# A change to a kernel

A Trainium2 kernel in raw Bass. Each change is traced through the code before it is run; then its result is given, and at the end why.

## The inputs

From the reference program:

~~~python
kernel_name = 'mk_perceiver_d1_seqx_r4_7af2ab'
~~~

The reference program's inputs, by name, type and shape:

~~~text
x: float32 [2, 256, 512]
ctx_1024: float32 [2, 4096, 256]
mask_BxS2_bf1: bool [2, 4096]
L0_xattn_Wq: float32 [512, 2048]
L0_xattn_Wk: float32 [256, 1024]
L0_xattn_Wv: float32 [256, 1024]
L0_xattn_Wo: float32 [2048, 512]
L0_attn_q_w: float32 [512, 512]
L0_attn_q_b: float32 [512]
L0_attn_k_w: float32 [512, 512]
L0_attn_k_b: float32 [512]
L0_attn_v_w: float32 [512, 512]
L0_attn_v_b: float32 [512]
L0_attn_o_w: float32 [512, 512]
L0_attn_o_b: float32 [512]
L0_ffn_gate_w: float32 [512, 8]
L0_ffn_w1: float32 [8, 512, 2048]
L0_ffn_b1: float32 [8, 2048]
L0_ffn_w2: float32 [8, 2048, 512]
L0_ffn_b2: float32 [8, 512]
L0_ffn_wd: float32 [8, 512, 32]
L0_ffn_wu: float32 [8, 32, 512]
L0_ffn_sw1: float32 [512, 2048]
L0_ffn_sb1: float32 [2048]
L0_ffn_sw2: float32 [2048, 512]
L0_ffn_sb2: float32 [512]
L0_ffn_swd: float32 [512, 32]
L0_ffn_swu: float32 [32, 512]
~~~

## The kernel

This version passes the check below. Parts that the changes do not touch are left out, as marked.

~~~python
import concourse.bass as bass
from concourse import mybir
from contextlib import ExitStack
F32 = mybir.dt.float32
F32R = mybir.dt.float32r
BF16 = mybir.dt.bfloat16
U8 = mybir.dt.uint8
U32 = mybir.dt.uint32
ACT = mybir.ActivationFunctionType
ALU = mybir.AluOpType
AX = mybir.AxisListType
P = 128
BANK = 512
B, TQ, D = 2, 256, 512
TT = B * TQ // P
RT = TQ // P
KC = D // P
# ... lines 18 to 28 left out
    def sb(self, name, shape, dt=F32):
        return self.ctx.enter_context(self.nc.sbuf_tensor(f"{self.tag}_{name}", shape, dt))
# ... lines 31 to 34 left out
class Chain:
    def __init__(self, eng, sem):
        self.eng, self.sem, self.n = eng, sem, 0
    def link(self, ins):
        self.n += 1
        ins.then_inc(self.sem, 1)
        self.eng.wait_ge(self.sem, self.n)
# ... lines 42 to 71 left out
    at = i * KC // RT * D + c % (KC // RT) * D
# ... lines 73 to 78 left out
def queries(nc, x, wq, ctx_in, q_dram, X, ident, prob):
# ... lines 80 to 82 left out
    with ExitStack() as ctx:
        t = Tensors(nc, ctx, "qry")
        ln = ln_scratch(t)
        xn = t.sb("xn", [P, TT, D])
        xh, xl = t.sb("xh", [P, KC, B * TQ], F32R), t.sb("xl", [P, KC, B * TQ], F32R)
# ... lines 88 to 91 left out
        x_ld, ident_ok, var_ready, root_ready, xn_ready = (t.sem(n) for n in ("x_ld", "ident_ok", "var_ready", "root_ready", "xn_ready"))
        xT_ps, xT_hi, xT_lo, w_hi, w_lo, q_ps, q_done, chain, ctx_ld = (
            t.sem(n) for n in ("xT_ps", "xT_hi", "xT_lo", "w_hi", "w_lo", "q_ps", "q_done", "chain", "ctx_ld"))
# ... lines 95 to 116 left out
        def _(v):
            ch = Chain(v, chain)
# ... lines 119 to 181 left out
def cross(nc, ctx_in, mask, wk, wv, wo, q_dram, v_dram, attn_w, X, ident, prob):
# ... lines 183 to 208 left out
        at = b * PER_BATCH + FIRST + (QT if b else 0)
# ... lines 210 to 218 left out
    with ExitStack() as ctx:
# ... lines 220 to 375 left out
        def _(pool):
# ... lines 377 to 379 left out
            def output_low(u):
                pool.wait_ge(s["w_hi"], wo_count(u))
                nc.gpsimd.tensor_tensor(wol[:, :, :], wo_sb[:, :, :], woh[:, :, :].bitcast(F32), ALU.subtract).then_inc(s["w_lo"], 1)
            def keys_low(u):
                pool.wait_ge(s["w_hi"], wk_count(u))
                nc.gpsimd.tensor_tensor(wl[:, :, :], wf[:, :, :], wh[:, :, :].bitcast(F32), ALU.subtract).then_inc(s["w_lo"], 1)
            def mask_bias(b):
                pool.wait_ge(s["mask_ld"], (b + 1) * 32)
                for n in range(MASKS):
                    k = S // MASKS
                    nc.gpsimd.tensor_scalar(maskb[:, n * k:(n + 1) * k], mask_u8[n // 2][:, n % 2 * k:(n % 2 + 1) * k],
                                            1.0, -NEG, ALU.subtract, ALU.mult).then_inc(s["mask_ok"], 1)
# ... lines 392 to 429 left out
        def _(act):
# ... lines 431 to 436 left out
            def pt_high(u, k):
# ... lines 438 to 440 left out
                act.activation(pth[:, k % PT, :], tp[k % PT][:, :], ACT.Copy).then_inc(s["pt_hi"], 1)
            def values_high(u, n):
# ... lines 443 to 445 left out
                act.activation(vh[:, n % VR, :, :], vraw[:, :, :], ACT.Copy).then_inc(s["v_hi"], 1)
            def keys_high(R, n, op):
                act.wait_ge(s["ring_full"], R + (k_at(n, op) + 1))
                act.activation(kh[:, n % KR, :], ring[k_at(n, op) % RING][:, :], ACT.Copy).then_inc(s["keys_hi"], 1)
            def keys_weight_high(u):
                act.wait_ge(s["wk_ld"], u * 16 + 16)
                act.activation(wh[:, :, :], wf[:, :, :], ACT.Copy).then_inc(s["w_hi"], 1)
            def query_high(u, R):
                act.wait_ge(s["q_ld"], u * 16 + 16)
                act.wait_ge(s["ring_full"], R)
                act.activation(qh[:, :, :], qf[:, :, :], ACT.Copy).then_inc(s["q_hi"], 1)
            def output_weight_high(u, done):
                act.wait_ge(s["wo_ld"], u * 16 + 16)
                act.wait_ge(s["ring_full"], done)
                act.activation(woh[:, :, :], wo_sb[:, :, :], ACT.Copy).then_inc(s["w_hi"], 1)
            def output_high(u):
                act.wait_ge(s["pv_done"], u * SCH + SCH)
                act.activation(oh, ov[:, :], ACT.Copy).then_inc(s["o_hi"], 1)
            def context_high(b, n, c):
                at = first_op(b) + ctx_at(n, c)
                act.wait_ge(s["ring_full"], first_base(b) + at + 1)
                act.activation(ctxh[:, c, n * BANK:(n + 1) * BANK], ring[at % RING][:, :], ACT.Copy).then_inc(s["keys_hi"], 1)
            def values_weight_high(b, quad):
# ... lines 469 to 471 left out
                act.activation(kh[:, quad * CC:(quad + 1) * CC, :], wv_raw(quad), ACT.Copy).then_inc(s["q_hi"], 1)
# ... lines 473 to 551 left out
        def _(v):
            def pt_low(u, k):
                v.wait_ge(s["pt_hi"], u * SCH + (k + 1))
                v.tensor_tensor(ptl[:, k % PT, :], tp[k % PT][:, :], pth[:, k % PT, :].bitcast(F32), ALU.subtract).then_inc(s["pt_lo"], 1)
            def keys_low(b, R, u, n, op):
                v.wait_ge(s["keys_hi"], k_count(b, u, n))
                v.tensor_tensor(kl[:, n % KR, :], ring[k_at(n, op) % RING][:, :], kh[:, n % KR, :].bitcast(F32), ALU.subtract).then_inc(s["ring_free"], 1)
            def scores_out(R, n, t, op):
                at = s_at(n, t, op)
                v.wait_ge(s["ring_full"], R + (at + 1))
                v.sem_inc(s["scores_seen"], 1)
                v.tensor_tensor_reduce(probs(t, n * BANK, (n + 1) * BANK), ring[at % RING][:, :], maskb[:, n * BANK:(n + 1) * BANK],
                                       op0=ALU.add, op1=ALU.max, scale=1.0, scalar=NEG, accum_out=mx[:, t, n:n + 1]).then_inc(s["ring_free"], 1)
            def maxima(R, op):
                v.wait_ge(s["ring_free"], R + (s_at(SB - 1, QT - 1, op) + 1))
                v.tensor_reduce(nmax[:, :], mx[:, :, :], op=ALU.max, axis=AX.X, negate=True).then_inc(s["max_ready"], 1)
            def inverse(u):
                v.wait_ge(s["p_ready"], u * (QT * SB) + QT * SB)
                v.tensor_reduce(rinv[:, :], rs[:, :, :], op=ALU.add, axis=AX.X).then_inc(s["inv_chain"], 1)
# ... lines 571 to 573 left out
                v.tensor_scalar(rinv[:, :], rinv[:, :], anyv[:, 0:1], None, ALU.mult).then_inc(s["inv_chain"], 1)
            def residual(b, R, at, t, u):
                if t == 0:
                    v.wait_ge(s["inv_chain"], u * 3 + 3)
                if t >= RT:
                    v.wait_ge(s["ring_free"], R + (at - RT + 1))
                v.wait_ge(s["ring_full"], R + (at + 1))
                w = X[:, b * RT + t % RT, :]
                v.scalar_tensor_tensor(w, ring[at % RING][:, :], rinv[:, t:t + 1], w, ALU.mult, ALU.add).then_inc(s["ring_free"], 1)
            def output_low(u):
                v.wait_ge(s["o_hi"], u + 1)
                v.tensor_tensor(ol, ov[:, :], oh.bitcast(F32), ALU.subtract).then_inc(s["o_lo"], 1)
            def query_low(b, u):
                v.wait_ge(s["q_hi"], q_count(b, u))
                v.tensor_tensor(ql[:, :, :], qf[:, :, :], qh[:, :, :].bitcast(F32), ALU.subtract).then_inc(s["q_lo"], 1)
            def context_low(b, n, c):
                at = first_op(b) + ctx_at(n, c)
                v.wait_ge(s["keys_hi"], ctx_count(b, n, c))
                v.tensor_tensor(ctxl[:, c, n * BANK:(n + 1) * BANK], ring[at % RING][:, :],
                                ctxh[:, c, n * BANK:(n + 1) * BANK].bitcast(F32), ALU.subtract).then_inc(s["ring_free"], 1)
            def values_weight_low(b, quad):
                v.wait_ge(s["q_hi"], wv_count(b, quad))
                v.tensor_tensor(kl[:, quad * CC:(quad + 1) * CC, :], wv_raw(quad), kh[:, quad * CC:(quad + 1) * CC, :].bitcast(F32),
                                ALU.subtract).then_inc(s["q_lo"], 1)
# ... lines 598 to 603 left out
            def any_valid(b):
                v.wait_ge(s["mask_ok"], (b + 1) * MASKS)
                for n in range(SB):
                    v.tensor_reduce(anyp[:, n:n + 1], maskb[:, n * BANK:(n + 1) * BANK], op=ALU.max, axis=AX.X).then_inc(s["any_chain"], 1)
                v.wait_ge(s["any_chain"], b * (SB + 2) + SB)
                v.tensor_reduce(anyv[:, :], anyp[:, :], op=ALU.max, axis=AX.X).then_inc(s["any_chain"], 1)
# ... lines 610 to 612 left out
            def first_part(b):
                u = b * HKV - 1
                R = first_base(b)
# ... lines 616 to 688 left out
        def _(pe):
# ... lines 690 to 726 left out
            def score(R, n, t, op):
# ... lines 728 to 731 left out
                rows = slice(t % RT * P, (t % RT + 1) * P)
# ... lines 733 to 819 left out
def selfattn(nc, a, X, ident, prob):
# ... lines 821 to 825 left out
    with ExitStack() as ctx:
        t = Tensors(nc, ctx, "att")
        ln = ln_scratch(t)
        xn = t.sb("xn", [P, TT, D])
        xh, xl = t.sb("xh", [P, KC, B * TQ], F32R), t.sb("xl", [P, KC, B * TQ], F32R)
# ... lines 831 to 847 left out
        bank = [t.ps(f"bank{i}") for i in range(8)]
        s_ps = (bank[0:1], bank[1:3])
        t_ps = (bank[3:4], bank[4:6])
# ... lines 851 to 861 left out
        def _(sp):
# ... lines 863 to 865 left out
            for i, n in enumerate(("v", "o")):
                sp.dma_start(vo_bias[:, i, :], a[f"L0_attn_{n}_b"].rearrange("(o d) -> o d", o=1).to_broadcast([P, D])).then_inc(s["vo_ld"], 16)
        @block.gpsimd
        def _(pool):
# ... lines 870 to 876 left out
            pool.wait_ge(s["xn_ready"], 1)
            nc.gpsimd.tensor_tensor(X[:, :, :], X[:, :, :], vo_bias[:, 1:2, :].to_broadcast([P, TT, D]), ALU.add).then_inc(s["xb_ok"], 1)
            def keys(n, it):
                nc.gpsimd.tensor_copy(ks[it][:, :], kT[:, bass.ds(n, 1), it * P:(it + 1) * P].rearrange("p o j -> p (o j)")).then_inc(s["ks_ok"], 1)
            def values(n, it, first):
                if not first:
                    pool.wait_ge(s["o_ps"], n * RT + (it - 1))
                    pool.sem_inc(s["pool_seen"], 1)
                nc.gpsimd.tensor_copy(vs[it][:, :, :], V[:, bass.ds(n, 1), 0:it + 1, :].rearrange("p o r j -> p (o r) j")).then_inc(s["vs_ok"], 1)
            def normalise(n, it):
                for hs, done in parts(n, it)[:1]:
                    pool.wait_ge(s["inv_ok"], done)
                    pool.sem_inc(s["pool_seen"], 1)
                    w = sc[it][:, hs, :]
                    nc.gpsimd.tensor_tensor(w, w, rsum[it][:, hs].unsqueeze(2).to_broadcast([P, HC // (it + 1), (it + 1) * P]), ALU.mult).then_inc(s["norm_ok"], 1)
# ... lines 892 to 910 left out
        def _(v):
            ch = Chain(v, s["chain"])
            def weight(i):
                w, c = i // KC, i % KC
                if w < 3:
                    v.wait_ge(s["wT_hi"], i + 1)
                    v.tensor_tensor(wTl[w][:, c, :], bank[i % 4][:, :], wTh[w][:, c, :].bitcast(F32), ALU.subtract).then_inc(s["wT_ok"], 1)
# ... lines 918 to 921 left out
            v.engine_nop().then_inc(s["xn_ready"], 1)
# ... lines 923 to 926 left out
            for c in range(KC):
                v.wait_ge(s["xT_hi"], c + 1)
                v.tensor_tensor(xl[:, c, :], bank[4 + c][:, :], xh[:, c, :].bitcast(F32), ALU.subtract).then_inc(s["xT_lo"], 1)
            v.wait_ge(s["bias_ok"], 1)
            v.wait_ge(s["consts"], 3)
# ... lines 932 to 940 left out
            def scores(n, it):
                J = (it + 1) * P
                for j, (hs, done) in enumerate(parts(n, it)):
                    v.wait_ge(s["s_ps"], done)
                    v.sem_inc(s["s_seen"], 1)
# ... lines 946 to 951 left out
                    v.tensor_scalar(nmax[it][:, hs], mx[it][:, hs], -1.0, None, ALU.mult).then_inc(s["max_ok"], 1)
            def inverse(n, it):
# ... lines 954 to 956 left out
                if it == 1:
                    v.wait_ge(s["inv_ok"], done)
                    w = sc[it][:, hs, :]
                    v.tensor_tensor(w, w, rsum[it][:, hs].unsqueeze(2).to_broadcast([P, HC // 2, 2 * P]), ALU.mult).then_inc(s["norm2_ok"], 1)
# ... lines 961 to 982 left out
            for i in range(TT):
                v.wait_ge(s["v_ps"], i + 1)
                v.tensor_tensor(V.rearrange("p (b c) r n -> p b r c n", b=B)[:, i // RT, i % RT], bank[4 + i][:, :].rearrange("p (c n) -> p c n", c=KC),
                                vo_bias[:, 0, :].rearrange("p (c n) -> p c n", c=KC), ALU.add).then_inc(s["v_ok"], 1)
# ... lines 987 to 992 left out
            for i in range(TT):
                v.wait_ge(s["out_ps"], i + 1)
                v.tensor_tensor(X[:, i, :], X[:, i, :], bank[i][:, :], ALU.add).then_inc(s["out_ok"], 1)
        @block.scalar
        def _(act):
            act.activation(ln["table"][:, :], ident[:, 0:1], ACT.Sqrt)
            act.wait_ge(s["var_ready"], 1)
            act.activation(ln["root"][:, :], ln["veps"][:, :], ACT.Sqrt).then_inc(s["root_ready"], 1)
            def weight(i):
                act.wait_ge(s["wT_ps"], i + 1)
                act.activation(wTh[i // KC][:, i % KC, :], bank[i % 4][:, :], ACT.Copy).then_inc(s["wT_hi"], 1)
            for i in range(2 * KC):
                weight(i)
            for c in range(KC):
                act.wait_ge(s["xT_ps"], c + 1)
                act.activation(xh[:, c, :], bank[4 + c][:, :], ACT.Copy).then_inc(s["xT_hi"], 1)
# ... lines 1009 to 1022 left out
            def turned(n, it):
                for j in range(it + 1):
                    act.wait_ge(s["t_ps"], n * BANKS + (it + j + 1))
                    act.activation(cT[it][:, j, :], t_ps[it][j][:, :], ACT.Copy).then_inc(s["cT_ok"], 1)
# ... lines 1027 to 1037 left out
        def _(pe):
# ... lines 1039 to 1050 left out
            pe.matmul(bank[4][:, 0:2 * KC], bias_rows[:, :], ident[0:2 * KC, 0:2 * KC], start=True, stop=True).then_inc(s["bias_ps"], 1)
            pe.wait_ge(s["xn_ready"], 1)
            pe.wait_ge(s["bias_ok"], 1)
            for c in range(KC):
                for i in range(TT):
                    m = pe.transpose(bank[4 + c][:, i * P:(i + 1) * P], xn[:, i, c * P:(c + 1) * P], ident[:, :])
                m.then_inc(s["xT_ps"], 1)
            pe.wait_ge(s["xT_lo"], KC)
# ... lines 1059 to 1075 left out
            def transposes(n, it, first):
# ... lines 1077 to 1079 left out
                for j in range(it + 1):
# ... lines 1081 to 1084 left out
                    m.then_inc(s["t_ps"], 1)
# ... lines 1086 to 1106 left out
            for i in range(TT):
                pe.wait_ge(s["k_ok"], i + 1)
                for n, (y, wt, c) in enumerate((y, wt, c) for y, wt in ((xl, wTh), (xh, wTl), (xh, wTh)) for c in range(KC)):
# ... lines 1110 to 1114 left out
            with pe.Fori(2, N - 1) as n:
                steps(n, False, False, False)
            steps(N - 1, False, False, True)
            values(N - 1, 1, False)
            for i in range(TT):
                pe.wait_ge(s["o_ok"], (i // RT + 1) * (U // B))
# ... lines 1121 to 1127 stand in the diff
    F = 4 * D
    FC = F // P
    R = 32
    STRIDE = 1024
    SB1 = E * KC
    PG = 4
# ... lines 1134 to 1139 stand in the diff
        w2_1 = t.sb("w2_1", [P, FC, D])
# ... lines 1141 to 1147 stand in the diff
        lg = t.sb("lg", [P, TT, E])
        small = t.sb("small", [P, TT])
        top, topp = t.sb("top", [P, TT, 8]), t.sb("topp", [P, TT, 8])
        topi, topf = t.sb("topi", [P, TT, 8], U32), t.sb("topf", [P, TT, 8])
        onehot = t.sb("onehot", [P, TT, K, E])
        cnt = t.sb("cnt", [P, TT, K, E])
        ids = t.sb("ids", [P, TT, K])
        tri, all1 = t.sb("tri", [P, P]), t.sb("all1", [P, P])
# ... lines 1156 to 1170 stand in the diff
        with ExitStack() as first:
            f = Tensors(nc, first, "sh")
            xn = f.sb("xn", [P, TT, D])
            xnT = f.sb("xnT", [P, KC, B * TQ])
            xTh, xTl = f.sb("xTh", [P, KC, B * TQ], F32R), f.sb("xTl", [P, KC, B * TQ], F32R)
            s1h, s1l = ([f.sb(f"{n}{i}", [P, KC, P], F32R) for i in range(2)] for n in ("s1h", "s1l"))
            s2h, s2l = ([f.sb(f"{n}{i}", [P, D], F32R) for i in range(2)] for n in ("s2h", "s2l"))
# ... lines 1178 to 1181 left out
        lgT = rows[0:E, 0, :]
        rS = bufT[0:R, 0, :, :].rearrange("p c n -> p (c n)")[:, 0:B * TQ]
        second = ctx.enter_context(ExitStack())
        f = Tensors(nc, second, "ex")
# ... lines 1186 to 1193 stand in the diff
            sp.dma_start(gate[:, :, :], a["L0_ffn_gate_w"].rearrange("(c p) e -> p c e", p=P)).then_inc(s["gate_ld"], 16)
            for g in range(FC // PG):
                w = slice(g * PG * P, (g + 1) * PG * P)
                sp.dma_start(w1[1][:, :, w], a["L0_ffn_sw1"][:, w].rearrange("(c p) n -> p c n", p=P)).then_inc(sw_ld[min(g, 2)], 16)
# ... lines 1198 to 1201 left out
            def expert_loads(e, i):
                for c in range(KC):
                    sp.dma_start(w1[i][:, c, :], a["L0_ffn_w1"][bass.ds(e, 1), c * P:(c + 1) * P, :].rearrange("o p n -> (o p) n")).then_inc(w1_ld[i], 16)
                sp.dma_start(wd[i][:, :, :], a["L0_ffn_wd"][bass.ds(e, 1), :, :].rearrange("o (c p) r -> p (o c) r", p=P)).then_inc(ad_ld[i], 16)
                sp.dma_start(wu[i][:, :], a["L0_ffn_wu"][bass.ds(e, 1), :, :].rearrange("o r n -> (o r) n")).then_inc(ad_ld[i], 16)
            def expert_loads2(e, i):
# ... lines 1208 to 1217 stand in the diff
            expert_loads(1, 1)
            expert_loads2(1, 1)
            with sp.Fori(0, (E - 2) // 2) as m:
                for q in range(2):
                    e = m * 2 + q
# ... lines 1223 to 1228 stand in the diff
            sp.wait_ge(s["stored"], TT * 16)
# ... lines 1230 to 1248 stand in the diff
            ln_vector(v, ch, X, xn, ln, s["root_ready"], s["var_ready"])
            v.engine_nop().then_inc(s["xn_ready"], 1)
            for c in range(KC):
                v.wait_ge(s["xT_ok"], c + 1)
                v.tensor_tensor(xTl[:, c, :], bank[c][:, :], xTh[:, c, :].bitcast(F32), ALU.subtract).then_inc(s["xT_lo"], 1)
            v.wait_ge(s["bT_ps"], 2)
            v.tensor_copy(b1_cols[:, :], bank[7][:, 0:P]).then_inc(s["bT_ok"], 1)
            v.tensor_copy(b_cols[:, :], bank[7][:, P:P + SB1 + FC]).then_inc(s["bT_ok"], 1)
            def first_low(n, q):
                v.wait_ge(s["s1_hi"], n + 1)
                v.tensor_tensor(s1l[q][:, :, :], w1[1][:, :, bass.ds(n * P, P)], s1h[q][:, :, :].bitcast(F32), ALU.subtract).then_inc(s["s1_lo"], 1)
            def second_low(n, q):
                v.wait_ge(s["s2_hi"], n + 1)
                v.tensor_tensor(s2l[q][:, :], w2[1][:, bass.ds(n, 1), :].rearrange("p o n -> p (o n)"), s2h[q][:, :].bitcast(F32), ALU.subtract).then_inc(s["s2_lo"], 1)
            def shared(n, q, left):
                v.wait_ge(s["sh_hi"], n + 1)
                v.tensor_tensor(hl[q][:, :], hf[q][:, :], hh[q][:, :].bitcast(F32), ALU.subtract).then_inc(s["sh_lo"], 1)
                if left > 2:
                    first_low(n + 2, q)
                if left > 1:
                    second_low(n + 1, 1 - q)
            first_low(0, 0)
            v.wait_ge(s["lgT_ps"], 1)
# ... lines 1272 to 1278 stand in the diff
            ch.link(v.tensor_tensor(lg[:, :, :], lg[:, :, :], small[:, :].unsqueeze(2).to_broadcast([P, TT, E]), ALU.subtract))
            ch.link(v.tensor_scalar(lg[:, :, :], lg[:, :, :], LOWEST, None, ALU.max))
            for i in range(TT):
                v.max(top[:, i, :], lg[:, i, :]).then_inc(s["chain"], 1)
            ch.n += TT
            v.wait_ge(s["chain"], ch.n)
# ... lines 1285 to 1287 left out
            ch.link(v.tensor_copy(topf[:, :, :], topi[:, :, :]))
            for i in range(TT):
                for k in range(K):
                    v.tensor_scalar(onehot[:, i, k, :], iota8[:, :], topf[:, i, k:k + 1], None, ALU.is_equal).then_inc(s["oh_ok"], 1)
# ... lines 1292 to 1294 left out
            ch.link(v.tensor_reduce(small[:, :], prob[:, :, :], op=ALU.add, axis=AX.X))
            ch.link(v.reciprocal(small[:, :], small[:, :]))
            ch.link(v.tensor_tensor(topp[:, :, :], topp[:, :, :], small[:, :].unsqueeze(2).to_broadcast([P, TT, 8]), ALU.mult))
            v.wait_ge(s["cnt_ps"], 1)
            ch.link(v.tensor_tensor(cnt[:, :, :, :].rearrange("p i k e -> p (i k e)"), bank[7][:, 0:TT * K * E],
                                    onehot[:, :, :, :].rearrange("p i k e -> p (i k e)"), ALU.mult))
            v.wait_ge(s["oh_ok"], TT * K)
# ... lines 1302 to 1331 stand in the diff
            v.wait_ge(s["rows_ok"], K)
            def turned(e):
# ... lines 1334 to 1368 stand in the diff
            r = s["rows_ld"]
            act.dma_start(b1_rows[:, :], a["L0_ffn_b1"].rearrange("e (c p) -> (e c) p", p=P)).then_inc(r, 16)
            act.dma_start(b_rows[0:SB1, :], a["L0_ffn_b2"].rearrange("e (c p) -> (e c) p", p=P)).then_inc(r, 16)
            act.dma_start(b_rows[SB1:SB1 + FC, :], a["L0_ffn_sb1"].rearrange("(c p) -> c p", p=P)).then_inc(r, 16)
            act.dma_start(sb2[:, :], a["L0_ffn_sb2"].rearrange("(o d) -> o d", o=1).to_broadcast([P, D])).then_inc(r, 16)
            act.wait_ge(s["var_ready"], 1)
            act.activation(ln["root"][:, :], ln["veps"][:, :], ACT.Sqrt).then_inc(s["root_ready"], 1)
            for c in range(KC):
                act.wait_ge(s["xT_ps"], c + 1)
                act.activation(xTh[:, c, :], bank[c][:, :], ACT.Copy)
                act.activation(xnT[:, c, :], bank[c][:, :], ACT.Copy).then_inc(s["xT_ok"], 1)
            def first_high(n, q, early):
                if not early:
                    act.wait_ge(s["sh_ps"], n - 1)
                act.activation(s1h[q][:, :, :], w1[1][:, :, bass.ds(n * P, P)], ACT.Copy).then_inc(s["s1_hi"], 1)
            def second_high(n, q, early):
                if not early:
                    act.wait_ge(s["s2_ps"], n - 1)
                act.activation(s2h[q][:, :], w2[1][:, bass.ds(n, 1), :].rearrange("p o n -> p (o n)"), ACT.Copy).then_inc(s["s2_hi"], 1)
            def shared(n, q, early, left):
# ... lines 1389 to 1391 left out
                act.activation(hf[q][:, :], h_ps[q][:, :], ACT.Gelu, bias=b_cols[:, bass.ds(SB1 + n, 1)]).then_inc(s["sh_ok"], 1)
# ... lines 1393 to 1395 left out
                act.activation(hh[q][:, :], hf[q][:, :], ACT.Copy).then_inc(s["sh_hi"], 1)
                if left > 2:
                    first_high(n + 2, q, False)
                if left > 1:
                    second_high(n + 1, 1 - q, n == 0 if early else False)
# ... lines 1401 to 1407 left out
            act.activation(topp[:, :, :], top[:, :, :], ACT.Exp).then_inc(s["exp_ok"], 1)
            act.wait_ge(s["bT_ok"], 2)
            for n in range(6):
                if n == 2:
                    act.wait_ge(sw_ld[1], 32)
                shared(n, n % 2, n < 2, FC - n)
# ... lines 1414 to 1459 stand in the diff
            for c in range(KC):
                for i in range(TT):
                    m = pe.transpose(bank[c][:, i * P:(i + 1) * P], xn[:, i, c * P:(c + 1) * P], ident[:, :])
                m.then_inc(s["xT_ps"], 1)
            pe.wait_ge(s["rows_ld"], 64)
            pe.transpose(bank[7][:, 0:P], b1_rows[:, :], ident[:, :]).then_inc(s["bT_ps"], 1)
            pe.transpose(bank[7][:, P:P + SB1 + FC], b_rows[:, :], ident[0:SB1 + FC, 0:SB1 + FC]).then_inc(s["bT_ps"], 1)
            pe.wait_ge(s["xT_ok"], KC)
            pe.wait_ge(s["gate_ld"], 16)
            for c in range(KC):
                m = pe.matmul(bank[6][0:E, :], gate[:, c, :], xnT[:, c, :], start=c == 0, stop=c == KC - 1)
            m.then_inc(s["lgT_ps"], 1)
            def shared_hidden(n, q, early=False):
                pe.wait_ge(s["s1_lo"], n + 1)
                if not early:
                    pe.wait_ge(s["sh_ok"], n - 1)
                for i, (w, y, c) in enumerate((w, y, c) for w, y in ((s1l, xTh), (s1h, xTl), (s1h, xTh)) for c in range(KC)):
                    m = pe.matmul(h_ps[q][:, :], w[q][:, c, :], y[:, c, :], start=i == 0, stop=i == 3 * KC - 1)
# ... lines 1478 to 1485 left out
            def id_rows(k):
                for i in range(TT):
                    m = pe.matmul(bank[7][:, i * P:(i + 1) * P], ids[:, i, k:k + 1].to_broadcast([P, P]), ident[:, :], start=True, stop=True)
                m.then_inc(s["rows_ps"], 1)
            pe.wait_ge(s["xT_lo"], KC)
            shared_hidden(0, 0, True)
            pe.wait_ge(s["bT_ok"], 2)
            pe.wait_ge(s["lgT_ok"], 1)
            for i in range(TT):
                m = pe.transpose(bank[7][:, LG_AT + i * E:LG_AT + (i + 1) * E], rows[0:E, 0, i * P:(i + 1) * P], ident[0:E, 0:E])
            m.then_inc(s["lg_ps"], 1)
            shared_hidden(1, 1, True)
            pe.wait_ge(s["sad_ld"], 48)
            for c in range(KC):
                m = pe.matmul(bank[6][0:R, :], wd[1][:, c, :], xnT[:, c, :], start=c == 0, stop=c == KC - 1)
            m.then_inc(s["sr_ps"], 1)
# ... lines 1502 to 1508 stand in the diff
                    m = pe.matmul(bank[7][:, i * K * E:(i + 1) * K * E], (tri if q == i else all1)[:, :], onehot[:, q, :, :].rearrange("p k e -> p (k e)"),
                                  start=q == 0, stop=q == i)
            m.then_inc(s["cnt_ps"], 1)
            for n in range(2, 6):
# ... lines 1513 to 1519 stand in the diff
                    id_rows(1)
            with pe.Fori(3, FC // 2 - 1) as m:
                for q in range(2):
                    shared_hidden(m * 2 + (q + 1), 1 - q)
                    shared_out(m * 2 + q, q)
            shared_hidden(FC - 1, 1)
            shared_out(FC - 2, 0)
            shared_out(FC - 1, 1)
# ... lines 1528 to 1564 stand in the diff
                    for q in range(2):
                        fc = 2 * n + q
                        for c in range(KC):
                            m = pe.matmul(h_ps[n % 2][:, q * SL:(q + 1) * SL], w1[i][:, c, fc * P:(fc + 1) * P], bufT[:, i, c, :], start=c == 0, stop=c == KC - 1)
                    m.then_inc(s["h_ps"], 1)
                for n in range(4):
                    layer1(n)
                if not first:
# ... lines 1573 to 1590 stand in the diff
                    if c % 2 == 0 and not first:
                        pe.wait_ge(s["y_ok"], e * 2 + c // 2 - 1)
                    o = y_ps[c // 2][:, c % 2 * SL:(c % 2 + 1) * SL]
                    for n in range(FC):
                        pe.matmul(o, w2[i][:, n, c * P:(c + 1) * P], hT[:, n, :], start=n == 0, stop=False)
# ... lines 1596 to 1621 stand in the diff
        ident = t.sb("ident", [P, P])
        with ExitStack() as three:
            prob = Tensors(nc, three, "crs").sb("prob", [P, RT, S])
            queries(nc, a["x"], a["L0_xattn_Wq"], a["ctx_1024"], q_dram, X, ident, prob)
# ... lines 1626 to 1632 stand in the diff
    from concourse import mybir as _mybir
    from concourse.bass_utils import run_bass_kernel_spmd as _run
    nc = _bacc.Bacc("TRN2", target_bir_lowering=False, num_devices=1)
    arrays, args = {}, {}
    for name, value in inputs.items():
# ... lines 1638 to 1641 left out
        args[name] = nc.dram_tensor(f"in_{name}", a.shape, _mybir.dt.from_np(a.dtype), kind="ExternalInput").ap()
    out = nc.dram_tensor("out_x", (B, TQ, D), _mybir.dt.float32, kind="ExternalOutput").ap()
# ... lines 1644 to 1646 left out
~~~

## The check

Each version is built for the chip and then run in the instruction-level simulator with its race detector on. The run must end, and the outputs must be finite and agree with the reference within bounds. A version can fail by a data race, a semaphore race, a deadlock, NaN or inf, wrong values, a read of memory that it has not written, or a refusal by the build. The simulator fills memory that was never written with NaN and refuses most reads of bytes that still belong to an earlier tile. The race detector takes semaphore waits and drains, with what follows from them, as order. Queue order serves between TensorE's matmuls and transposes, except in the row-tile case below; on another engine it does not order a compute instruction's write after an earlier compute instruction's read, whatever the distance. It also counts as data races, when nothing orders them, two engines on one PSUM bank and 32-partition quadrant, reads included; two matmuls from different row tiles of one tiling mode into one bank and quadrant; and two Pool instructions in which different Q7 cores both read or both write the same 16 partitions, the cores being counted from each operand's start partition. A wait on an engine's compute instruction covers its earlier compute instructions. Most reads of SBUF or PSUM bytes last written under another tensor's name are refused, padding included.

## Change 1, to the kernel above

~~~diff
--- before.py
+++ after.py
@@ -1121,7 +1121,7 @@
                 for c in range(KC):
                     m = pe.matmul(bank[i][:, :], oT[:, i // RT * KC + c, i % RT * P:(i % RT + 1) * P], woT[:, c, :], start=c == 0, stop=c == KC - 1)
                 m.then_inc(s["out_ps"], 1)
-def experts(nc, a, out, X, ident):
+def experts(nc, a, out, buf_dram, y_dram, X, ident):
     E, K = 8, 2
     CAP = int(B * TQ * 1.25 / E)
     SL = K * CAP
@@ -1134,6 +1134,7 @@
     LG_AT = 256
     OUT_ORDER = (2, 3, 0, 1)
     LOWEST = -87.5
+    NOWHERE = 65536.0
     with ExitStack() as ctx:
         t = Tensors(nc, ctx, "moe")
         w1 = [t.sb(f"w1_{i}", [P, KC, F]) for i in range(2)]
@@ -1141,7 +1142,9 @@
         wd = [t.sb(f"wd_{i}", [P, KC, R]) for i in range(2)]
         wu = [t.sb(f"wu_{i}", [R, D]) for i in range(2)]
         gate = t.sb("gate", [P, KC, E])
-        xh, xl = t.sb("xh", [P, TT, D], F32R), t.sb("xl", [P, TT, D], F32R)
+        xe = t.sb("xe", [CAP, 2, K, D])
+        at, far = t.sb("at", [P, TT, K]), t.sb("far", [P, TT, K])
+        idx = t.sb("idx", [P, TT, K], U32)
         sb2 = t.sb("sb2", [P, D])
         b1_cols, b_cols = t.sb("b1_cols", [P, P]), t.sb("b_cols", [P, SB1 + FC])
         prob = t.sb("prob", [P, TT, E])
@@ -1156,15 +1159,14 @@
         iota8, iotaS = t.sb("iota8", [P, E]), t.sb("iotaS", [P, CAP])
         ecol = t.sb("ecol", [P, E])
         rows = t.sb("rows", [CAP, K, B * TQ])
-        sel = t.sb("sel", [P, TT, 2 * SL], F32R)
         bufT = t.sb("bufT", [P, 2, KC, SL])
         rT = t.sb("rT", [R, SL])
         bank = [t.ps(f"bank{i}") for i in range(8)]
         h_ps, y_ps, t_ps, c_ps = bank[0:2], bank[2:4], bank[4:6], bank[6:8]
-        names = ("consts", "chain", "var_ready", "root_ready", "xn_ready", "rows_ld", "gate_ld", "xT_ps", "xT_ok", "xT_lo", "x_hi", "bT_ps", "bT_ok",
+        names = ("consts", "chain", "var_ready", "root_ready", "xn_ready", "rows_ld", "gate_ld", "xT_ps", "xT_ok", "xT_lo", "bT_ps", "bT_ok",
                  "lgT_ps", "lgT_ok", "lg_ps", "lm_ok", "exp_ok", "oh_ok", "cnt_ps", "ids_ok", "rows_ps", "rows_ok",
                  "s1_hi", "s1_lo", "s2_hi", "s2_lo", "sh_ps", "sh_ok", "sh_hi", "sh_lo", "s2_ps", "sad_ld", "sr_ps", "sr_ok", "so_ps", "so_ok",
-                 "sel_ok", "g_ps", "g_ok", "h_ps", "h_ok", "r_ps", "r_ok", "y_ps", "y_ok", "yt_ps", "yt_hi", "yt_lo", "comb_ok", "c_ps", "c_ok", "stored")
+                 "zeroed", "routed", "xe_ld", "g_ps", "g_ok", "h_ps", "h_ok", "r_ps", "y_ps", "y_ok", "yt_ps", "yt_hi", "yt_lo", "y_st", "c_ps", "c_ok", "stored")
         s = {n: t.sem(n) for n in names}
         w1_ld, w2_ld, ad_ld = ([t.sem(f"{n}{i}") for i in range(2)] for n in ("w1_ld", "w2_ld", "ad_ld"))
         sw_ld = [t.sem(f"sw_ld{i}") for i in range(3)]
@@ -1186,8 +1188,10 @@
         w2 = [f.sb("w2_0", [P, FC, D]), w2_1]
         hT = f.sb("hT", [P, FC, SL])
         yT = f.sb("yT", [P, KC, SL])
+        y_rows = f.sb("y_rows", [CAP, 2, K, D])
         yh, yl = f.sb("yh", [CAP, K, D], F32R), f.sb("yl", [CAP, K, D], F32R)
         comb = f.sb("comb", [CAP, K, B * TQ], F32R)
+        y_got = w1[(E - 2) % 2][:, :, :].rearrange("p c f -> p (c f)")[:, 0:TT * K * D].rearrange("p (i k d) -> p i k d", i=TT, k=K)
         block = ctx.enter_context(nc.Block())
         @block.sync
         def _(sp):
@@ -1208,10 +1212,21 @@
                 for c in range(4):
                     sp.dma_start(w2[i][:, c * 4:(c + 1) * 4, :],
                                  a["L0_ffn_w2"][bass.ds(e, 1), c * 4 * P:(c + 1) * 4 * P, :].rearrange("o (c p) n -> p (o c) n", p=P)).then_inc(w2_ld[i], 16)
+            def rows_load(e, q):
+                sp.dma_start(xe[:, q, :, :], buf_dram[bass.ds(e, 1), :, :, :].rearrange("o k s d -> s (o k) d")).then_inc(s["xe_ld"], 16)
+            def rows_store(e, q):
+                sp.wait_ge(s["yt_hi"], e * K + K)
+                sp.dma_start(y_dram[bass.ds(e, 1), :, :, :].rearrange("o k s d -> s (o k) d"), y_rows[:, q, :, :]).then_inc(s["y_st"], 16)
+            sp.wait_ge(s["consts"], 1)
+            for m in range(E // 2):
+                sp.dma_start(buf_dram[2 * m:2 * m + 2, :, :, :].rearrange("e k s d -> s (e k) d"), xe[:, :, :, :].rearrange("s q k d -> s (q k) d")).then_inc(s["zeroed"], 16)
             expert_loads(0, 0)
-            sp.wait_ge(s["x_hi"], 2)
+            sp.wait_ge(s["routed"], TT * K * 16)
+            rows_load(0, 0)
             sp.wait_ge(s["sh_ps"], FC)
             expert_loads2(0, 0)
+            sp.wait_ge(s["xe_ld"], 16)
+            rows_load(1, 1)
             sp.wait_ge(s["s1_lo"], FC)
             sp.wait_ge(s["s2_lo"], FC)
             sp.wait_ge(s["so_ps"], TT)
@@ -1223,6 +1238,9 @@
                     sp.wait_ge(s["y_ps"], e * 2 + 2)
                     expert_loads(e + 2, q)
                     expert_loads2(e + 2, q)
+                    rows_load(e + 2, q)
+                    rows_store(e, q)
+            rows_store(E - 2, 0)
             for i in range(TT):
                 sp.wait_ge(s["c_ok"], E * K * TT - TT + i + 1)
                 sp.dma_start(out[i // RT, i % RT * P:(i % RT + 1) * P, :], X[:, i, :]).then_inc(s["stored"], 16)
@@ -1230,19 +1248,34 @@
         @block.gpsimd
         def _(pool):
             c = s["consts"]
+            nc.gpsimd.memset(xe[:, :, :, :], 0.0).then_inc(c, 1)
             nc.gpsimd.memset(all1[:, :], 1.0).then_inc(c, 1)
             nc.gpsimd.memset(tri[:, :], 1.0).then_inc(c, 1)
             nc.gpsimd.iota(iota8[:, :], pattern=[[1, E]], base=0, channel_multiplier=0, allow_small_or_imprecise_dtypes=True).then_inc(c, 1)
             nc.gpsimd.iota(iotaS[:, :], pattern=[[1, CAP]], base=1, channel_multiplier=0, allow_small_or_imprecise_dtypes=True).then_inc(c, 1)
             nc.gpsimd.iota(ecol[:, :], pattern=[[STRIDE, E]], base=1, channel_multiplier=1, allow_small_or_imprecise_dtypes=True).then_inc(c, 1)
-            pool.wait_ge(c, 5)
+            pool.wait_ge(c, 6)
             nc.gpsimd.affine_select(out=tri[:, :], in_=tri[:, :], compare_op=ALU.is_ge, fill=0.0,
                                     base=0, pattern=[[1, P]], channel_multiplier=-1).then_inc(c, 1)
             pool.wait_ge(s["rows_ld"], 64)
             nc.gpsimd.tensor_scalar(sb2[:, :], sb2[:, :], 0.2, None, ALU.mult).then_inc(c, 1)
-            pool.wait_ge(c, 7)
+            pool.wait_ge(c, 8)
             pool.wait_ge(s["xn_ready"], 1)
             nc.gpsimd.tensor_tensor(X[:, :, :], X[:, :, :], sb2[:, :].unsqueeze(1).to_broadcast([P, TT, D]), ALU.add).then_inc(c, 1)
+            pool.wait_ge(s["zeroed"], E // 2 * 16)
+            pool.wait_ge(s["ids_ok"], K)
+            for i in range(TT):
+                for k in range(K):
+                    nc.gpsimd.indirect_dma_start(buf_dram[:, :, :, :].rearrange("e k s d -> (e k s) d"), bass.IndirectOffsetOnAxis(idx[:, i, k:k + 1], 0),
+                                                 xn[:, i, :], None, bounds_check=E * SL - 1, oob_is_err=False).then_inc(s["routed"], 16)
+            pool.wait_ge(s["y_ps"], (E - 2) * 2 + 2)
+            nc.gpsimd.memset(y_got, 0.0).then_inc(c, 1)
+            pool.wait_ge(c, 10)
+            pool.wait_ge(s["y_st"], E * 16)
+            for i in range(TT):
+                for k in range(K):
+                    nc.gpsimd.indirect_dma_start(y_got[:, i, k, :], None, y_dram[:, :, :, :].rearrange("e k s d -> (e k s) d"),
+                                                 bass.IndirectOffsetOnAxis(idx[:, i, k:k + 1], 0), bounds_check=(E - 1) * SL - 1, oob_is_err=False).then_inc(s["routed"], 16)
         @block.vector
         def _(v):
             ch = Chain(v, s["chain"])
@@ -1272,7 +1305,7 @@
             v.tensor_copy(lgT, bank[6][0:E, :]).then_inc(s["lgT_ok"], 1)
             first_low(1, 1)
             second_low(0, 0)
-            v.wait_ge(s["consts"], 6)
+            v.wait_ge(s["consts"], 7)
             v.wait_ge(s["lg_ps"], 1)
             ch.link(v.tensor_copy(lg[:, :, :], bank[7][:, LG_AT:LG_AT + TT * E].rearrange("p (i e) -> p i e", e=E)))
             ch.link(v.tensor_reduce(small[:, :], lg[:, :, :], op=ALU.max, axis=AX.X))
@@ -1302,30 +1335,26 @@
             v.tensor_reduce(ids[:, :, :].rearrange("p i k -> p (i k)"), cnt[:, :, :, :].rearrange("p i k e -> p (i k) e"), op=ALU.add, axis=AX.X).then_inc(s["chain"], 1)
             ch.n += 1
             v.wait_ge(s["chain"], ch.n)
+            ch.link(v.tensor_scalar(far[:, :, :], ids[:, :, :], CAP + 0.5, NOWHERE, ALU.is_gt, ALU.mult))
+            ch.link(v.scalar_tensor_tensor(at[:, :, :], topf[:, :, 0:K], float(SL), ids[:, :, :], ALU.mult, ALU.add))
+            ch.link(v.tensor_tensor(at[:, :, :], at[:, :, :], far[:, :, :], ALU.add))
+            for k in range(K):
+                v.tensor_scalar(idx[:, :, k], at[:, :, k], float(k * CAP - 1), None, ALU.add).then_inc(s["ids_ok"], 1)
             v.scalar_tensor_tensor(ids[:, :, :], topf[:, :, 0:K], float(STRIDE), ids[:, :, :], ALU.mult, ALU.add).then_inc(s["ids_ok"], 1)
-            def select(p):
-                for j, k, i in ((j, k, i) for j in range(2) for k in range(K) for i in range(TT)):
-                    at = j * SL + k * CAP
-                    m = v.tensor_scalar(sel[:, i, at:at + CAP], iotaS[:, :], cnt[:, i, k, bass.ds(p * 2 + j, 1)], None, ALU.is_equal)
-                m.then_inc(s["sel_ok"], 1)
             def combine(e):
                 for k in range(K):
-                    m = v.tensor_scalar(comb[:, k, :], rows[:, k, :], ecol[0:CAP, bass.ds(e, 1)], None, ALU.is_equal)
-                m.then_inc(s["comb_ok"], 1)
+                    v.tensor_scalar(comb[:, k, :], rows[:, k, :], ecol[0:CAP, e:e + 1], None, ALU.is_equal).then_inc(s["yt_lo"], 1)
             for n in range(2, 6):
                 shared(n, n % 2, FC - n)
                 if n >= 4:
                     v.wait_ge(s["rows_ps"], n - 3)
                     v.tensor_copy(rows[:, n - 4, :], bank[7][0:CAP, :]).then_inc(s["rows_ok"], 1)
-            v.wait_ge(s["x_hi"], 1)
-            v.tensor_tensor(xl[:, :, :], xn[:, :, :], xh[:, :, :].bitcast(F32), ALU.subtract).then_inc(s["x_hi"], 1)
             with v.Fori(3, FC // 2 - 1) as m:
                 for q in range(2):
                     shared(m * 2 + q, q, FC)
             shared(FC - 2, 0, 2)
             shared(FC - 1, 1, 1)
-            select(0)
-            v.wait_ge(s["consts"], 8)
+            v.wait_ge(s["consts"], 9)
             for n, i in enumerate(OUT_ORDER):
                 v.wait_ge(s["so_ps"], n + 1)
                 v.scalar_tensor_tensor(X[:, i, :], bank[2 + i][:, :], 0.2, X[:, i, :], ALU.mult, ALU.add).then_inc(s["so_ok"], 1)
@@ -1334,35 +1363,33 @@
                 for k in range(K):
                     v.wait_ge(s["yt_hi"], e * K + (k + 1))
                     v.tensor_tensor(yl[:, k, :], t_ps[k][0:CAP, :], yh[:, k, :].bitcast(F32), ALU.subtract).then_inc(s["yt_lo"], 1)
-            def residual(e):
+            def residual():
                 for k in range(K):
                     for i in range(TT):
                         n = k * TT + i
-                        v.wait_ge(s["c_ps"], e * (K * TT) + (n + 1))
+                        v.wait_ge(s["c_ps"], n + 1)
                         v.scalar_tensor_tensor(X[:, i, :], c_ps[n % 2][:, :], topp[:, i, k:k + 1], X[:, i, :], ALU.mult, ALU.add).then_inc(s["c_ok"], 1)
+            def residual_got():
+                v.wait_ge(s["routed"], 2 * TT * K * 16)
+                for k in range(K):
+                    for i in range(TT):
+                        v.scalar_tensor_tensor(X[:, i, :], y_got[:, i, k, :], topp[:, i, k:k + 1], X[:, i, :], ALU.mult, ALU.add).then_inc(s["chain"], 1)
+                    ch.n += TT
+                    v.wait_ge(s["chain"], ch.n)
             def biased(e):
                 for c in range(KC):
                     v.wait_ge(s["y_ps"], e * 2 + (c // 2 + 1))
                     m = v.tensor_scalar(yT[:, c, :], y_ps[c // 2][:, c % 2 * SL:(c % 2 + 1) * SL], b_cols[:, bass.ds(e * KC + c, 1)], None, ALU.add)
                     if c % 2:
                         m.then_inc(s["y_ok"], 1)
-            def expert(e, first, pair=None):
-                if pair is not None:
-                    v.wait_ge(s["g_ps"], pair * KC + KC)
-                    select(pair + 1)
-                if not first:
-                    turned(e - 1)
-                    residual(e - 1)
-                combine(e)
+            biased(0)
+            with v.Fori(1, E - 1) as e:
                 biased(e)
-            expert(0, True, 0)
-            with v.Fori(0, (E - 4) // 2) as m:
-                expert(m * 2 + 1, False)
-                expert(m * 2 + 2, False, m + 1)
-            for e in range(E - 3, E):
-                expert(e, False)
+            residual_got()
+            combine(E - 1)
+            biased(E - 1)
             turned(E - 1)
-            residual(E - 1)
+            residual()
         @block.scalar
         def _(act):
             act.activation(ln["table"][:, :], ident[:, 0:1], ACT.Sqrt)
@@ -1414,46 +1441,50 @@
                 if n == 0:
                     act.wait_ge(s["sr_ps"], 1)
                     act.activation(rS, bank[6][0:R, :], ACT.Gelu).then_inc(s["sr_ok"], 1)
-                if n == 4:
-                    act.activation(xh[:, :, :], xn[:, :, :], ACT.Copy).then_inc(s["x_hi"], 1)
             act.wait_ge(sw_ld[2], (FC // PG - 2) * 32)
             with act.Fori(3, FC // 2 - 1) as m:
                 for q in range(2):
                     shared(m * 2 + q, q, False, FC)
             shared(FC - 2, 0, False, 2)
             shared(FC - 1, 1, False, 1)
-            def gathered(p):
-                for c in range(KC):
-                    act.wait_ge(s["g_ps"], p * KC + (c + 1))
-                    act.activation(bufT[:, :, c, :], t_ps[c % 2][:, 0:2 * SL].rearrange("p (j n) -> p j n", j=2), ACT.Copy).then_inc(s["g_ok"], 1)
+            def fetched(e, j):
+                for m in range(2):
+                    act.wait_ge(s["g_ps"], e * 2 + (m + 1))
+                    act.activation(bufT[:, j, 2 * m:2 * m + 2, :], t_ps[m][:, 0:2 * SL].rearrange("p (c n) -> p c n", c=2), ACT.Copy).then_inc(s["g_ok"], 1)
             def hidden(e, n):
                 act.wait_ge(s["h_ps"], e * (FC // 2) + (n + 1))
                 for q in range(2):
                     m = act.activation(hT[:, 2 * n + q, :], h_ps[n % 2][:, q * SL:(q + 1) * SL], ACT.Gelu, bias=b1_cols[:, bass.ds(e * FC + (2 * n + q), 1)])
                 m.then_inc(s["h_ok"], 1)
-            def turned(e):
+            def turned(e, q):
+                act.wait_ge(s["y_st"], e * 16)
                 for k in range(K):
                     act.wait_ge(s["yt_ps"], e * K + (k + 1))
-                    act.activation(yh[:, k, :], t_ps[k][0:CAP, :], ACT.Copy).then_inc(s["yt_hi"], 1)
-            def expert(e, first, pair=None):
+                    act.activation(y_rows[:, q, k, :], t_ps[k][0:CAP, :], ACT.Copy).then_inc(s["yt_hi"], 1)
+            def expert(e, q, first=False, last=False):
                 for n in range(4):
                     hidden(e, n)
                 if not first:
-                    turned(e - 1)
+                    turned(e - 1, 1 - q)
                 hidden(e, 4)
                 act.wait_ge(s["r_ps"], e + 1)
-                act.activation(rT[:, :], bank[6][0:R, 0:SL], ACT.Gelu).then_inc(s["r_ok"], 1)
+                act.activation(rT[:, :], bank[6][0:R, 0:SL], ACT.Gelu)
                 for n in range(5, FC // 2):
                     hidden(e, n)
-                if pair is not None:
-                    gathered(pair + 1)
-            gathered(0)
-            expert(0, True)
-            with act.Fori(0, (E - 2) // 2) as m:
-                expert(m * 2 + 1, False, m)
-                expert(m * 2 + 2, False)
-            expert(E - 1, False)
-            turned(E - 1)
+                if not last:
+                    fetched(e + 1, 1 - q)
+            act.sem_inc(s["y_st"], 16)
+            fetched(0, 0)
+            expert(0, 0, first=True)
+            expert(1, 1)
+            with act.Fori(1, (E - 2) // 2) as m:
+                expert(m * 2, 0)
+                expert(m * 2 + 1, 1)
+            expert(E - 2, 0)
+            expert(E - 1, 1, last=True)
+            for k in range(K):
+                act.wait_ge(s["yt_ps"], (E - 1) * K + (k + 1))
+                act.activation(yh[:, k, :], t_ps[k][0:CAP, :], ACT.Copy).then_inc(s["yt_hi"], 1)
         @block.tensor
         def _(pe):
             pe.wait_ge(s["xn_ready"], 1)
@@ -1502,7 +1533,7 @@
             shared_out(0, 0, True)
             shared_hidden(2, 0)
             shared_out(1, 1)
-            pe.wait_ge(s["consts"], 6)
+            pe.wait_ge(s["consts"], 7)
             pe.wait_ge(s["oh_ok"], TT * K)
             for i in range(TT):
                 for q in range(i + 1):
@@ -1513,7 +1544,7 @@
                 shared_hidden(n + 1, (n + 1) % 2)
                 shared_out(n, n % 2)
                 if n == 3:
-                    pe.wait_ge(s["ids_ok"], 1)
+                    pe.wait_ge(s["ids_ok"], K + 1)
                     id_rows(0)
                 if n == 4:
                     pe.wait_ge(s["rows_ok"], 1)
@@ -1528,37 +1559,34 @@
             pe.wait_ge(s["sr_ok"], 1)
             for i in OUT_ORDER:
                 pe.matmul(bank[2 + i][:, :], rS[:, i * P:(i + 1) * P], wu[1][:, :], start=False, stop=True).then_inc(s["so_ps"], 1)
-            def gather(p):
-                pe.wait_ge(s["sel_ok"], p + 1)
-                for c in range(KC):
-                    if c >= 2:
-                        pe.wait_ge(s["g_ok"], p * KC + (c - 1))
-                    for i in range(TT):
-                        for part in (xl, xh):
-                            m = pe.matmul(t_ps[c % 2][:, 0:2 * SL], part[:, i, c * P:(c + 1) * P], sel[:, i, :],
-                                          start=i == 0 and part is xl, stop=i == TT - 1 and part is xh)
-                    m.then_inc(s["g_ps"], 1)
+            def fetch(e, j, early=False):
+                pe.wait_ge(s["xe_ld"], e * 16 + 16)
+                if not early:
+                    pe.wait_ge(s["yt_hi"], e * K - K)
+                for m in range(2):
+                    for c in range(2):
+                        for k in range(K):
+                            at = c * SL + k * CAP
+                            p = pe.transpose(t_ps[m][:, at:at + CAP], xe[:, j, k, (2 * m + c) * P:(2 * m + c + 1) * P], ident[0:CAP, 0:CAP])
+                    p.then_inc(s["g_ps"], 1)
             def turn(e):
                 pe.wait_ge(s["y_ok"], e * 2 + 2)
                 for k in range(K):
                     for c in range(KC):
                         m = pe.transpose(t_ps[k][0:CAP, c * P:(c + 1) * P], yT[:, c, k * CAP:(k + 1) * CAP], ident[:, :])
                     m.then_inc(s["yt_ps"], 1)
-            def scatter(e, first, start, stop):
-                if start == 0:
-                    pe.wait_ge(s["comb_ok"], e + 1)
-                    pe.wait_ge(s["yt_lo"], e * K + K)
-                for n in range(start, stop):
+            def scatter():
+                pe.wait_ge(s["yt_lo"], 2 * K)
+                for n in range(K * TT):
                     k, i = n // TT, n % TT
-                    if not (first and n < 2):
-                        pe.wait_ge(s["c_ok"], e * (K * TT) + (n - 1))
+                    if n >= 2:
+                        pe.wait_ge(s["c_ok"], n - 1)
                     for part in (yl, yh):
                         m = pe.matmul(c_ps[n % 2][:, :], comb[:, k, i * P:(i + 1) * P], part[:, k, :], start=part is yl, stop=part is yh)
                     m.then_inc(s["c_ps"], 1)
-            def expert(e, i, uses, before, pair=None):
-                first = before == 0
+            def expert(e, i, uses, first=False, last=False):
                 pe.wait_ge(w1_ld[i], uses * 64)
-                pe.wait_ge(s["g_ok"], uses * KC)
+                pe.wait_ge(s["g_ok"], e * 2 + 2)
                 def layer1(n):
                     if not (first and n < 2):
                         pe.wait_ge(s["h_ok"], e * (FC // 2) + (n - 1))
@@ -1573,18 +1601,13 @@
                     turn(e - 1)
                 layer1(4)
                 pe.wait_ge(ad_ld[i], uses * 32)
-                if before == 2:
-                    pe.wait_ge(s["c_ok"], (e - 1) * (K * TT))
                 for c in range(KC):
                     m = pe.matmul(bank[6][0:R, 0:SL], wd[i][:, c, :], bufT[:, i, c, :], start=c == 0, stop=c == KC - 1)
                 m.then_inc(s["r_ps"], 1)
                 for n in range(3):
                     layer1(5 + n)
-                    if not first:
-                        pe.wait_ge(s["r_ok"], e + 1)
-                        scatter(e - 1, before == 1, 2 * n, 2 * n + 2)
-                if pair is not None:
-                    gather(pair + 1)
+                if not last:
+                    fetch(e + 1, 1 - i, first)
                 pe.wait_ge(w2_ld[i], uses * 64)
                 pe.wait_ge(s["h_ok"], e * (FC // 2) + FC // 2)
                 for c in range(KC):
@@ -1596,26 +1619,24 @@
                     m = pe.matmul(o, wu[i][:, c * P:(c + 1) * P], rT[:, :], start=False, stop=True)
                     if c % 2:
                         m.then_inc(s["y_ps"], 1)
-                    if c == 0 and not first:
-                        scatter(e - 1, before == 1, 6, K * TT)
-            pe.wait_ge(s["x_hi"], 2)
             pe.wait_ge(s["rows_ok"], K)
             pe.wait_ge(s["so_ok"], 2)
-            gather(0)
+            fetch(0, 0, True)
             pe.wait_ge(s["so_ok"], TT)
             pe.wait_ge(s["sh_ok"], FC)
-            expert(0, 0, 1, 0)
-            expert(1, 1, 1, 1, 0)
-            with pe.Fori(0, (E - 4) // 2) as m:
-                expert(m * 2 + 2, 0, m + 2, 2)
-                expert(m * 2 + 3, 1, m + 2, 2, m + 1)
-            expert(E - 2, 0, E // 2, 2)
-            expert(E - 1, 1, E // 2, 2)
+            expert(0, 0, 1, first=True)
+            expert(1, 1, 1)
+            with pe.Fori(1, (E - 2) // 2) as m:
+                expert(m * 2, 0, m + 1)
+                expert(m * 2 + 1, 1, m + 1)
+            expert(E - 2, 0, E // 2)
+            expert(E - 1, 1, E // 2, last=True)
             turn(E - 1)
-            scatter(E - 1, False, 0, K * TT)
+            scatter()
 def perceiver(nc, a, out):
     q_dram = nc.dram_tensor("q_scratch", [H, HD, B * TQ], F32, kind="Internal").ap()
     v_dram = nc.dram_tensor("v_scratch", [B, HKV, P, SCH, HD], F32, kind="Internal").ap()
+    buf_dram, y_dram = (nc.dram_tensor(n, [8, 2, 80, D], F32, kind="Internal").ap() for n in ("buf_scratch", "y_scratch"))
     with ExitStack() as ctx:
         t = Tensors(nc, ctx, "all")
         X = t.sb("X", [P, TT, D])
@@ -1626,7 +1647,7 @@
             cross(nc, a["ctx_1024"], a["mask_BxS2_bf1"], a["L0_xattn_Wk"], a["L0_xattn_Wv"], a["L0_xattn_Wo"], q_dram, v_dram,
                   [a[f"L0_attn_{n}_w"] for n in ("q", "k", "v")], X, ident, prob)
             selfattn(nc, a, X, ident, prob)
-        experts(nc, a, out, X, ident)
+        experts(nc, a, out, buf_dram, y_dram, X, ident)
 def kernel(**inputs):
     import numpy as _np
     import concourse.bacc as _bacc
~~~

### Trace

1. The diff in order, with P=128, TT=4, KC=4, E=8, K=2, CAP=80, SL=160, FC=16.
- `experts` gains `buf_dram` and `y_dram`, plus `NOWHERE`.
- `xh`, `xl` and `sel` go. `xe` [80,2,2,512], `at`, `far`, `idx` (U32), `y_rows` and the view `y_got` of `w1[0]` come.
- Semaphores `x_hi`, `sel_ok`, `r_ok`, `comb_ok` go. `zeroed`, `routed`, `xe_ld`, `y_st` come.
- SP: four zeroing stores, `rows_load`, `rows_store`. The output loop on `c_ok` stands as context.
- Pool: memset of `xe`, `consts` waits moved by one, eight indirect scatters, memset of `y_got`, eight indirect gathers.
- Vector: `far`, `at`, `idx`. `select` is gone. `combine` and `residual` serve only the last expert; `residual_got` is new.
- Scalar: `fetched` replaces `gathered`, `turned` writes `y_rows`, and `act.sem_inc(s["y_st"], 16)` is added.
- PE: `fetch` replaces `gather`, and `scatter()` runs once. `perceiver` makes the two DRAM scratches, 8x2x80 rows each.

2. `consts`: are the counts right? The increments are xe 1, all1 2, tri 3, iota8 4, iotaS 5, ecol 6, affine 7, sb2 8, X 9, y_got 10. The waits 1, 6, 8, 10 (Pool, SP) and 7, 9 (Vector, PE) match, and all increments come from one engine.

3. Zeroing and routing. SP waits `consts` 1, then issues 4 stores, so `zeroed` reaches 64. Pool waits `E // 2 * 16` = 64 and `ids_ok` 2, which is both `idx` writes. It scatters eight times, taking `routed` to 128. SP waits `TT * K * 16` = 128 before `rows_load(0, 0)`. That orders zero, scatter and load on `buf_dram`, and also the reuse of `xe`. Both waits take the full total, which is the safe form for DMA semaphores.

4. `xn` lives in the `first` stack, whose space `second` may reuse. Can `w2_0`, `hT` or `y_rows` overwrite it while the scatters read? `expert_loads2(0, 0)` follows the SP wait on `routed` 128. `hT` and `y_rows` follow `g_ok`, which needs `xe_ld`, which needs the same wait. No overlap remains.

5. `idx` values: slot number (from 1) + 160*expert + k*80 - 1. The first slot of expert 0, k=0 gives row 0; expert 7, k=1, slot 80 gives 1120+80+79 = 1279 = `E * SL - 1`. Slots above 80 get 65536 added and fall outside the bound. For the gather the bound is 7*160-1 = 1119, so expert 7 is skipped and the zeros of `y_got` stay. Rows 0 to 1119 of `y_dram` are all written by stores 0 to 6.

6. `xe_ld`: load 1 waits for 16. In the SP loop e=0 waits `y_ps` 2; PE reaches that only after `fetch(1)`, which waited 32. Middle trip e=3: `y_ps` 8 follows `fetch(4)` with 80. Last e=5 issues load 7, total 128, and `fetch(7)` waits 128. The overwritten slot was read by an earlier fetch.

7. Banks 4 and 5 in `fetch`. `fetch(0, 0, True)` follows `so_ok` 2, and `OUT_ORDER` starts 2, 3, which are banks 4 and 5. `fetch(2, 0)` waits `yt_hi` 2, so `turned(0)` has read them. `fetched(e)` is covered by `g_ok >= e * 2 + 2` before the next turn writes. The removed `r_ok` wait is covered: PE waits `h_ok` e*8+8, issued on ScalarE after the `rT` write, before it reads `rT`.

8. `y_st`. `sem_inc` gives 16, store e adds 16, and `turned(e)` waits e*16. `turned(1)` waits 16 and is satisfied by the `sem_inc` alone, so it may run with store 0 in flight. It raises `yt_hi` to 4, SP issues store 1, and there is no wait on `y_st` between stores. Then `turned(2)` waits 32: is store 0 the only one that can supply the second 16? Store 1 may be in flight too. The Trainium skill (DMA: Bandwidth & Descriptors) says completion is not FIFO per issuing engine, and that two in-flight DMAs sharing a semaphore can fill each other's counts. This is a possible semaphore race, followed by an overwrite of `y_rows[:, 0]`. The overwrite depends on store 0 lagging for about two experts' length. Pool's final wait of 128 = 16 + 7*16 is exact.

9. `y_got` overlays `w1[0]`. The memset waits `y_ps` 14, so expert 6 has ended, and `w1[0]` gets no load after e=6. Vector waits `routed` 256 before reading. That holds.

10. Tail of Vector: `biased(0)`, then e=1..6, `residual_got()`, `combine(7)`, `biased(7)`, `turned(7)`, `residual()`. Can `residual_got` stall the others? Its data needs store 6, then `yt_hi` 14, then `turn(6)`, then `y_ok` 14 from `biased(6)`, which is already issued. PE in expert 7 needs `y_ok` 13 and 14 at most for its outputs. No cycle. `yt_lo` gets 2 from `combine` and 2 from `turned`, and `scatter` waits 4.

11. `c_ok`. Increments appear only in `residual()`: K*TT = 8 instructions, called once. `residual_got` increments `chain` instead. PE's `scatter` waits `n - 1`, from 1 to 6, so it ends. `residual` waits `c_ps` 1..8 and also ends. Now the reader on SP, which is context and so unchanged: `sp.wait_ge(s["c_ok"], E * K * TT - TT + i + 1)`. For i=0 this is 64 - 4 + 1 = 61, for i=3 it is 64. The old code called `residual` once for each of 8 experts, reaching 64. The new one stops at 8.

12. Could anything else raise `c_ok`? The old `residual(e)` was its only writer, and the new hunks add none; `sem_inc` here acts on `y_st` alone. So SP stops at 61 on every schedule after all other engines finish, no output store is issued, and `stored` never reaches 64.

13. Space: 8 KiB of `xh` (4*512*4) and 8 KiB of `xl` go, with `sel` at 4*320*4 = 5 KiB. `xe` adds 8 KiB and `y_rows` 8 KiB. The per-partition sum does not grow.

14. Ranking. The unmet wait on `c_ok` (8 against 61) is certain on every schedule. The shared `y_st` semaphore of step 8 is met earlier in program order, but rests on how the detector treats DMAs of one queue. The forecast is a hang in SP's output loop, with a semaphore race as the second possibility.

Verdict before the run: it deadlocks (chance of passing: 3 in 100).

### Result

The version deadlocked.

~~~text
DeadlockException: Deadlock detected!
simulate(): machine quiescent with 5 timeline(s) still parked — deadlock:
  The program has branches, so an instruction said to be still to come may never run.
  Core 0: SP is stuck at I-11244 (DMACopy, kernel.py:1246): moe_c_ok (Sem244) is 8 and must be >= 61. Everything found on this core that adds to it has run; DVE I-11624 (TensorScalarPtr, kernel.py:1371) is the last in program order.
  Core 0: PE is stuck at I-13776 (EventSemaphore, just after kernel.py:1585): barrier_Pool_Activation_PE_DVE_SP_release (Sem97) is 0 and must be >= 1. PL I-13783 (EventSemaphore) would add 4, but comes 1 instruction after I-13782, where PL is stuck.
  Core 0: ACT is stuck at I-13774 (EventSemaphore, just after kernel.py:1487): barrier_Pool_Activation_PE_DVE_SP_release (Sem97) is 0 and must be >= 1. PL I-13783 (EventSemaphore) would add 4, but comes 1 instruction after I-13782, where PL is stuck.
  Core 0: DVE is stuck at I-13778 (EventSemaphore, just after kernel.py:1371): barrier_Pool_Activation_PE_DVE_SP_release (Sem97) is 0 and must be >= 1. PL I-13783 (EventSemaphore) would add 4, but comes 1 instruction after I-13782, where PL is stuck.
  Core 0: PL is stuck at I-13782 (EventSemaphore, just after kernel.py:1277): barrier_Pool_Activation_PE_DVE_SP_gather (Sem96) is 3 and must be >= 4. SP I-13779 (Drain, just after kernel.py:1246) would add 1, but comes 5 instructions after I-11244, where SP is stuck.
~~~

## Trying a fix

Steps 11 and 12 found it: SP parks with `moe_c_ok` at 8 against 61, the four barrier lines only following. The threshold must match the single `residual()`. Step 8's shared `y_st` count, which the message does not name, gets a wait too: each store is made to follow the previous one's completion.

~~~diff
--- before.py
+++ after.py
@@ -1217,4 +1217,5 @@
             def rows_store(e, q):
                 sp.wait_ge(s["yt_hi"], e * K + K)
+                sp.wait_ge(s["y_st"], e * 16 + 16)
                 sp.dma_start(y_dram[bass.ds(e, 1), :, :, :].rearrange("o k s d -> s (o k) d"), y_rows[:, q, :, :]).then_inc(s["y_st"], 16)
             sp.wait_ge(s["consts"], 1)
@@ -1243,5 +1244,5 @@
             rows_store(E - 2, 0)
             for i in range(TT):
-                sp.wait_ge(s["c_ok"], E * K * TT - TT + i + 1)
+                sp.wait_ge(s["c_ok"], K * TT - TT + i + 1)
                 sp.dma_start(out[i // RT, i % RT * P:(i % RT + 1) * P, :], X[:, i, :]).then_inc(s["stored"], 16)
             sp.wait_ge(s["stored"], TT * 16)
~~~

The output waits become 5 to 8, the second and final update of each `X[:, i, :]`, and `c_ok` reaches 8. Store e now waits for the `sem_inc` and stores 0 to e-1, so no uncounted `y_st` increment can stand in for a counted one. That wait needs only the `sem_inc` and earlier stores, so it adds no cycle, and the total stays 128. The remaining risk is a values or indirect-DMA fault that the hang hid. Chance of passing: 80 in 100.

The patched version passed the check.

The pass confirms that the output waits of 5 to 8 end and that the stored values agree; the patched version was not run on a chip. The second hunk cures the hang. The first adds an order that no message asked for. It gives up the overlap of consecutive `y_dram` stores and can hold SP at `rows_store`. One semaphore per `y_rows` slot would be another place to mend.

## Why change 1 failed

The rule is the code's own arithmetic: a wait above the total of all increments cannot be met. Before the change `residual(e)` ran for each of the 8 experts and added K * TT = 8 each time, so 64 matched SP's last wait. `residual_got()` now takes over seven experts and increments `s["chain"]` instead. A chip would hang too.

No message names `y_st`. The rule there is that an increment which a wait does not count is safe when it is ordered after that wait, or after the increments that the wait counted.

The trace in hindsight. The forecast of a hang in SP's output loop was right. Steps 11 and 12 decided it, and both hold.

Step 8's doubt was about stores 0 and 1 sharing `y_st`. The deadlock message reports no race, though ACT and Pool had passed their waits on `y_st` by then; the patched version adds a wait there. The Trainium skill (DMA: Bandwidth & Descriptors) advises one semaphore per in-flight slot. Step 10's finding of no cycle is borne out: PE, ACT, DVE and Pool all reached the final barrier.

To carry over. When a per-expert loop is cut to one call, or its increments move to another semaphore, recount the total and compare it with every wait on that semaphore, including those on other engines in lines the diff leaves as context.
